# A change to a kernel

A Trainium2 kernel in Tile for eight cores. Each change is traced through the code before it is run; then its result is given, and at the end why.

## The inputs

From the reference program:

~~~python
kernel_name = 'mk_seq_preln_d1_jaxref_r4_8b9ab8'
~~~

The reference program's inputs, by name, type and shape, before any split over the cores:

~~~text
L0_attn_x: bfloat16 [2, 1024, 512]
L0_attn_Wq: bfloat16 [512, 64]
L0_attn_Wk: bfloat16 [512, 64]
L0_attn_Wv: bfloat16 [512, 128]
L0_attn_Wo: bfloat16 [128, 512]
L0_attn_Wb: bfloat16 [512, 64]
L0_attn_bb: bfloat16 [64]
L0_attn_Wd: bfloat16 [512, 64]
L0_attn_bd: bfloat16 [64]
L0_ffn_w1: bfloat16 [1408, 512]
L0_ffn_w2: bfloat16 [1408, 512]
L0_ffn_w3: bfloat16 [512, 1408]
~~~

## The kernel

This version passes the check below.

~~~python
import numpy as np
import ml_dtypes
from concourse import mybir
import concourse.bass as bass
from concourse.libnrt import PhysicalAddress, get_dma_mask_from_physical, logical_to_physical_core_id
A = mybir.AluOpType
F = mybir.ActivationFunctionType
ET = mybir.EngineType
BF = mybir.dt.bfloat16
F32 = mybir.dt.float32
F16 = mybir.dt.float16
I16 = mybir.dt.int16
U16 = mybir.dt.uint16
ALL8 = ("core_a", "core_b", "hbm")
EPS_LN = 1e-5
EPS_Q = 1e-8
NW = 1408 * 512
LEV = [64, 32, 16, 8, 4]
NLEV = len(LEV)
NCOL = 9
def input_shard_spec():
    return {
        "L0_attn_x": ("core_a", ("core_b", "hbm"), None),
        "L0_ffn_w1": (ALL8, None),
        "L0_ffn_w2": (ALL8, None),
        "L0_ffn_w3": (ALL8, None),
    }
def _tables():
    C = 128
    r = np.arange(C)[:, None]
    t = np.arange(C)[None, :]
    M = np.zeros((C, NCOL + 1, C), np.float32)
    M[:, 0] = -1.0 * (r <= t)
    for i, b in enumerate(LEV):
        mid = t // (2 * b) * 2 * b + b
        M[:, 1 + i] = -1.0 * np.where(t < mid, (r > t) & (r < mid), (r >= mid) & (r <= t))
    for j in range(3):
        M[:, 6 + j] = -1.0 * ((r <= t) & (r > 4 * (t // 4) + j))
    M[:, 9] = -1.0 * (r > t)
    mask = np.zeros((C, 3, C), np.float32)
    s = np.arange(C)[:, None]
    mask[:, 0] = (s // 4 == t // 4) & (s <= t)
    for i, b in ((1, 4), (2, 8)):
        mask[:, i] = (s // (2 * b) == t // (2 * b)) & (s % (2 * b) < b) & (t % (2 * b) >= b)
    return M.reshape(C, -1), mask.reshape(C, -1)
def kernel(tc, ins, outs):
    nc = tc.nc
    out = outs[0]
    G8 = [list(range(8))]
    x = ins["L0_attn_x"]
    M_np, mask_np = _tables()
    mt_d = nc.inline_tensor(M_np.astype(np.float16), name="mt")
    mk_d = nc.inline_tensor(mask_np.astype(np.float16), name="mk")
    id_d = nc.inline_tensor(np.eye(128, dtype=np.float32).astype(ml_dtypes.bfloat16), name="ident")
    cm_np = np.zeros((8, 128, 5), np.float32)
    for c in range(8):
        m = [1.0 if j < c % 4 else 0.0 for j in range(3)]
        cm_np[c, :] = [1 - m[1], 1 - m[2], m[0], m[1], m[2]]
    cm_d = nc.inline_tensor(cm_np, name="coremask")
    v, s, pe, gp, sy = nc.vector, nc.scalar, nc.tensor, nc.gpsimd, nc.sync
    with tc.sbuf_pool(name="sb", bufs=1) as sb, tc.psum_pool(name="ps", bufs=1) as ps:
        def T(shape, dt, name):
            return sb.tile(shape, dt, name=name)
        def P(tag, shape=None, dt=F32, name=None):
            return ps.tile(shape or [128, 512], dt, name=name or tag, tag=tag)
        MP = [(0, 2), (2, 6), (6, 11)]
        KP = [(0, 6), (6, 11)]
        gall = T([128, 8, 4], F32, "gall")
        sall = T([128, 8, 130], BF, "sall")
        w12all = [T([128, 8, (b - a) * 128], BF, f"w12all{i}") for i, (a, b) in enumerate(MP)]
        w3all = [T([128, 8, (b - a) * 64], BF, f"w3all{i}") for i, (a, b) in enumerate(KP)]
        land = [T([128, 8, 512], BF, "land0"), T([128, 8, 256], BF, "land1"), T([128, 8, 256], BF, "land2")]
        shared = [gall, sall] + w12all + w3all + land
        with tc.collective(replica_groups=G8, shared_outs=[t[:] for t in shared], sems=13) as cc, \
                tc.manual_schedule(engines={ET.PE, ET.Activation, ET.DVE, ET.SP, ET.Pool}):
            sem = iter(cc.sems)
            def bcast(dst, src):
                h = next(sem)
                inc = cc.remote_dma_broadcast_einops(dst[:], src, remote_sem=h, repeat="R p f -> S p R f")
                cc.wait_inc(h, inc, acquire=[dst[:]])
            s.preload_act_table_set("natural_log_exp_and_others")
            x_sb = T([128, 2, 512], BF, "x_sb")
            W3 = T([128, 3, 4, 64], BF, "W3")
            Wv = T([128, 4, 128], BF, "Wv")
            Wq = T([128, 4, 64], BF, "Wq")
            stage = T([128, 4, 64], BF, "stage_wb")
            v4 = lambda nm: ins[nm][:, :].rearrange("(p a) k -> p a k", a=4)
            w12 = [T([88, 2, 512], BF, f"w{i}s") for i in (1, 2)]
            w3s = T([64, 1408], BF, "w3s")
            Mt = T([128, 1280], F16, "Mt")
            mk = T([128, 384], F16, "mk")
            wo = T([128, 512], BF, "wo")
            cm = T([128, 5], F32, "cm")
            ident = T([128, 128], BF, "ident_sb")
            brow = T([128, 128], BF, "brow")
            bst = T([1, 64], BF, "bst")
            bdc = T([128, 1], BF, "bdc")
            top = T([128, 128], BF, "top")
            sy.dma_start(out=x_sb[:, 0, :], in_=x[0, 0:128, :])
            sy.dma_start(out=stage[:], in_=v4("L0_attn_Wb"))
            sy.dma_start(out=x_sb[:, 1, :], in_=x[0, 128:256, :])
            sy.dma_start(out=W3[:, 1], in_=v4("L0_attn_Wd"))
            sy.dma_start(out=W3[:, 2], in_=v4("L0_attn_Wk"))
            for i, nm in enumerate(("L0_ffn_w1", "L0_ffn_w2")):
                sy.dma_start(out=w12[i][:], in_=ins[nm][:, :].rearrange("(j p) d -> p j d", j=2))
            sy.dma_start(out=Wv[:], in_=v4("L0_attn_Wv"))
            sy.dma_start(out=w3s[:], in_=ins["L0_ffn_w3"][:, :])
            sy.dma_start(out=Mt[:], in_=mt_d[:, :])
            sy.dma_start(out=Wq[:], in_=v4("L0_attn_Wq"))
            sy.dma_start(out=wo[:], in_=ins["L0_attn_Wo"][:, :])
            pid_sp = sy.partition_id()
            sy.dma_start(out=cm[:], in_=cm_d[bass.ds(pid_sp, 1), :, :].rearrange("o p f -> (o p) f"))
            gp.dma_start(out=ident[:], in_=id_d[:, :])
            gp.dma_start(out=bst[:], in_=ins["L0_attn_bb"][:].rearrange("(o k) -> o k", o=1))
            gp.memset(brow[:], 0.0)
            gp.dma_start(out=brow[0:1, 64:128], in_=ins["L0_attn_bd"][:].rearrange("(o k) -> o k", o=1))
            gp.memset(top[:], 0.0)
            gp.memset(top[0:1, :], 1.0)
            ones = T([128, 128], BF, "ones")
            gp.memset(ones[:], 1.0)
            onesf = T([128, 128], F32, "onesf")
            gp.memset(onesf[:], 1.0)
            neg = T([128, 128], F16, "neg")
            gp.memset(neg[:], -1.0)
            gp.tensor_scalar(out=brow[0:1, 0:64], in0=bst[:], scalar1=-1.0, scalar2=None, op0=A.mult)
            gp.dma_start(out=mk[:], in_=mk_d[:, :])
            for c in range(2):
                gp.dma_start(out=bdc[c * 64:(c + 1) * 64, :], in_=ins["L0_attn_bd"][:].rearrange("(k o) -> k o", o=1))
            kz = T([128, 516], BF, "kz")
            gp.memset(kz[:], 0.0)
            tl = T([128, 2], F32, "tl")
            gp.memset(tl[:], 1.0)
            bdf = T([128, 1], F32, "bdf")
            gp.tensor_copy(bdf[:], bdc[:])
            dmy = T([128, 128], BF, "dmy")
            v.memset(dmy[:], 0.0)
            epst = T([128, 1], F32, "epst")
            v.memset(epst[:], EPS_LN)
            gpart = T([128, 4], F32, "gpart")
            v.memset(gpart[:], 0.0)
            s_send = T([128, 130], BF, "s_send")
            v.memset(s_send[:, 128:130], 0.0)
            pid_v = v.partition_id()
            base_v = (pid_v // 4) * 4
            s.activation(W3[:, 0], stage[:], F.Copy, scale=-1.0)
            def fill(dst, n):
                for _ in range(n):
                    pe.matmul(dst[:, 0:128], lhsT=dmy[:], rhs=dmy[:], start=True, stop=True)
            fill(P("b4", name="DM"), 37)
            def stats(src, tag):
                st = T([128, 6], F32, "st" + tag)
                v.bn_stats(st[:], src)
                mv = T([128, 2], F32, "mv" + tag)
                return lambda: (v.bn_aggr(mv[:], st[:]), mv)[1]
            def rstd(mv, tag):
                lv = T([128, 1], F32, "lv" + tag)
                s.activation(lv[:], mv[:, 1:2], F.Ln, bias=epst[:])
                rs = T([128, 1], F32, "rs" + tag)
                s.activation(rs[:], lv[:], F.Exp, scale=-0.5)
                return rs
            xT = T([128, 4, 256], BF, "xT")
            hx = T([128, 2, 512], BF, "hx")
            tpx = [P("b3", [128, 4, 128], BF, "tpx0"), P("b7", [128, 4, 128], BF, "tpx1")]
            TM = [P(f"b{c}", name=f"TM{c}") for c in range(2)]
            KM = P("b4", name="KM")
            V = P("b2", name="V")
            def xpose(c):
                for a in range(4):
                    pe.transpose(tpx[c][:, a, :], hx[:, c, :].rearrange("p (d a) -> p a d", a=4)[:, a, :], ident[:])
            def proj(c):
                cs = slice(c * 128, (c + 1) * 128)
                for a in range(4):
                    pe.matmul(TM[c][:, 0:192], lhsT=xT[:, a, cs], rhs=W3[:, :, a, :], start=(a == 0), stop=False)
                pe.matmul(TM[c][:, 0:128], lhsT=top[:], rhs=brow[:], start=False, stop=True)
            def projv(c):
                cs = slice(c * 128, (c + 1) * 128)
                for a in range(4):
                    pe.matmul(V[:, c * 128:(c + 1) * 128], lhsT=xT[:, a, cs], rhs=Wv[:, a, :], start=(a == 0), stop=(a == 3))
            def projk(c, g, w):
                cs = slice(c * 128, (c + 1) * 128)
                o = (KM if g else V)[c * 64:(c + 1) * 64, g * 128:(g + 1) * 128]
                for a in range(4):
                    pe.matmul(o, lhsT=w[:, a, :], rhs=xT[:, a, cs], start=(a == 0), stop=(a == 3))
            def apply(dst, src, mv, rs):
                v.tensor_scalar(out=dst, in0=src, scalar1=mv[:, 0:1], scalar2=rs[:], op0=A.subtract, op1=A.mult)
            ab = T([88, 2, 1024], BF, "ab")
            ab3 = T([64, 1408], BF, "ab3")
            def absw(dst, src):
                v.tensor_scalar(out=dst.bitcast(U16), in0=src.bitcast(U16), scalar1=0x7FFF, scalar2=None, op0=A.bitwise_and)
            raw12 = T([128, 1408], BF, "raw12")
            tpw = {}
            def wpose(i, mm=(0, 11), kk=range(4)):
                if i < 2:
                    if i not in tpw:
                        tpw[i] = P(f"b{5 + i}", [128, 4, 176], BF, f"tpw{i}")
                    tp = tpw[i]
                    for k in kk:
                        for j in range(2):
                            pe.transpose(tp[:, k, j * 88:(j + 1) * 88], w12[i][:, j, k * 128:(k + 1) * 128], ident[0:88, 0:88])
                else:
                    if 2 not in tpw:
                        tpw[2] = P("b6", [128, 11, 64], BF, "tpw3")
                    tp = tpw[2]
                    for m in range(*mm):
                        pe.transpose(tp[:, m, :], w3s[:, m:1408:11], ident[0:64, 0:64])
            def wevac(i, p, f):
                a, b = MP[p]
                o = raw12[:, a * 128:b * 128].rearrange("p (q m w k) -> p w k q m", q=16, w=2, k=4)[:, i]
                f(o, tpw[i][:].rearrange("p k (q m) -> p k q m", m=11)[:, :, :, a:b])
            e = T([128, 2, 128], F32, "e")
            u = T([128, 2, 128], F32, "u")
            l = T([128, 2, 128], F32, "l")
            L = T([128, 2, 64], F16, "L")
            Lf = L[:].rearrange("p c k -> p (c k)")
            dtm = T([128, 2, 64], F32, "dtm")
            dk = T([128, 2, 64], F32, "dk")
            vsb = T([128, 2, 128], BF, "vsb")
            ek = T([128, 128], F32, "ek")
            uk = T([128, 128], F32, "uk")
            lk = T([128, 128], F32, "lk")
            def sp_u(dst, src):
                v.tensor_scalar(out=dst, in0=src, scalar1=1e18, scalar2=1.0, op0=A.min, op1=A.add)
            def sp_L(c):
                v.scalar_tensor_tensor(out=L[:, c], in0=TM[c][:, 0:64], scalar=6.0e4, in1=l[:, c, 0:64], op0=A.min, op1=A.max)
            def sp_d(c):
                v.tensor_tensor(out=dtm[:, c], in0=TM[c][:, 64:128], in1=l[:, c, 64:128], op=A.max)
            f0 = stats(x_sb[:, 0], "a0")
            mv0 = f0()
            f1 = stats(x_sb[:, 1], "a1")
            rs0 = rstd(mv0, "a0")
            mv1 = f1()
            rs1 = rstd(mv1, "a1")
            xc = T([128, 2, 512], BF, "xc")
            def centre(c, mv):
                v.tensor_scalar(out=xc[:, c], in0=x_sb[:, c], scalar1=mv[:, 0:1], scalar2=None, op0=A.subtract)
            apply(hx[:, 0], x_sb[:, 0], mv0, rs0)
            centre(0, mv0)
            xpose(0)
            wpose(0, kk=(0, 1))
            apply(hx[:, 1], x_sb[:, 1], mv1, rs1)
            xpose(1)
            wpose(0, kk=(2, 3))
            v.tensor_copy(xT[:, :, 0:128], tpx[0][:])
            v.tensor_copy(xT[:, :, 128:256], tpx[1][:])
            absw(ab[:, 0], w12[0][:].rearrange("p j d -> p (j d)"))
            absw(ab3[:, 0:704], w3s[:, 0:704])
            wevac(0, 0, s.copy)
            wevac(0, 1, s.copy)
            GP = P("b3", name="GP")
            def magsum(i):
                src, n, k1 = (ab[:, i], 88, 8) if i < 2 else (ab3, 64, 11)
                for k in range(k1):
                    pe.matmul(GP[:, i:i + 1], lhsT=src[:, k * 128:(k + 1) * 128], rhs=ones[0:n, 0:1], start=(k == 0), stop=(k == k1 - 1))
            proj(0)
            proj(1)
            s.activation(e[:, 0], TM[0][:, 0:128], F.Exp)
            s.activation(e[:, 1], TM[1][:, 0:128], F.Exp)
            projv(0)
            projv(1)
            sp_u(u[:, 0], e[:, 0])
            s.activation(l[:, 0], u[:, 0], F.Ln)
            sp_u(u[:, 1], e[:, 1])
            s.activation(l[:, 1], u[:, 1], F.Ln)
            for c in range(2):
                projk(c, 2, W3[:, 1])
            wpose(1)
            sp_L(0)
            absw(ab[:, 1], w12[1][:].rearrange("p j d -> p (j d)"))
            sp_L(1)
            s.copy(vsb[:], V[:, 0:256].rearrange("p (c d) -> p c d", c=2))
            wevac(0, 2, s.copy)
            sp_d(0)
            sp_d(1)
            for c in range(2):
                v.tensor_tensor(out=dk[:, c], in0=TM[c][:, 128:192], in1=dtm[:, c], op=A.mult)
            gp.tensor_scalar(out=xc[:, 1], in0=x_sb[:, 1], scalar1=mv1[:, 0:1], scalar2=None, op0=A.subtract)
            sfx = Mt[:, 1152:1280]
            SU = P("b7", name="SU")
            pe.matmul(SU[:, 64:128], lhsT=sfx, rhs=L[:, 1, :], start=True, stop=True)
            pe.matmul(SU[:, 128:192], lhsT=sfx, rhs=L[:, 0, :], start=True, stop=True)
            pe.matmul(SU[:, 0:64], lhsT=sfx, rhs=L[:, 0, :], start=True, stop=False)
            pe.matmul(SU[:, 0:64], lhsT=neg[:], rhs=L[:, 1, :], start=False, stop=True)
            for h in range(2):
                hs = slice(h * 64, h * 64 + 64)
                pe.matmul(SU[hs, 192:193], lhsT=L[:, 0, :], rhs=neg[:, 0:1], start=True, stop=False)
                pe.matmul(SU[hs, 192:193], lhsT=L[:, 1, :], rhs=neg[:, 0:1], start=False, stop=True)
            pe.matmul(SU[64:128, 193:194], lhsT=L[:, 0, :], rhs=neg[:, 0:1], start=True, stop=True)
            DA = P("b5", name="DA")
            pe.matmul(DA[:], lhsT=Lf, rhs=Mt[:, 512:1024], start=True, stop=True)
            es = T([128, 192], F32, "es")
            s.activation(es[:], SU[:, 0:192], F.Exp)
            s.activation(ek[:], KM[:, 256:384], F.Exp, bias=bdf[:])
            for c in range(2):
                projk(c, 1, W3[:, 2])
            s.activation(s_send[:, 128:129], SU[:, 192:193], F.Exp)
            s.activation(tl[64:128, 0:1], SU[64:128, 193:194], F.Exp)
            E = T([128, NCOL, 128], BF, "E")
            Ef = E[:].rearrange("p n t -> p (n t)")
            ks = T([128, 192], BF, "ks")
            v.tensor_tensor(out=ks[:, 0:128], in0=es[:, 0:128], in1=dk[:].rearrange("p c k -> p (c k)"), op=A.mult)
            v.tensor_tensor(out=ks[:, 128:192], in0=es[:, 128:192], in1=dk[:, 0], op=A.mult)
            sp_u(uk[:], ek[:])
            s.activation(lk[:], uk[:], F.Ln)
            s.activation(Ef[:, 512:1024], DA[:], F.Exp)
            absw(ab3[:, 704:1408], w3s[:, 704:1408])
            ST = P("b1", name="ST")
            for h in range(2):
                hs = slice(h * 64, h * 64 + 64)
                for c in range(2):
                    pe.matmul(ST[hs, 0:128], lhsT=ks[:, c * 64:(c + 1) * 64], rhs=vsb[:, c, :], start=(c == 0), stop=(c == 1))
            pe.matmul(ST[64:128, 128:256], lhsT=ks[:, 128:192], rhs=vsb[:, 0, :], start=True, stop=True)
            for c in range(2):
                projk(c, 0, Wq)
            DB = P("b0", name="DB")
            pe.matmul(DB[:], lhsT=Lf, rhs=Mt[:, 0:512], start=True, stop=True)
            qb = T([128, 128], BF, "qb")
            s.copy(qb[:], V[:, 0:128])
            for i in range(3):
                magsum(i)
            dkm = T([128, 128], F32, "dkm")
            dkb = T([128, 128], BF, "dkb")
            v.tensor_copy(s_send[:, 0:128], ST[:, 0:128])
            bcast(sall, s_send[:])
            v.scalar_tensor_tensor(out=dkm[:], in0=KM[:, 256:384], scalar=bdf[:], in1=lk[:], op0=A.add, op1=A.max)
            GD = P("b7", name="GD")
            GA = GD[:, 0:32]
            pe.matmul(GD[:, 128:256], lhsT=Lf, rhs=Mt[:, 1024:1152], start=True, stop=True)
            s.activation(Ef[:, 1024:1152], GD[:, 128:256], F.Exp)
            s.activation(Ef[:, 0:512], DB[:], F.Exp)
            for p in range(3):
                wevac(1, p, s.copy)
            v.tensor_copy(gpart[:, 0:3], GP[:, 0:3])
            bcast(gall, gpart[:])
            v.tensor_tensor(out=dkb[:], in0=KM[:, 128:256], in1=dkm[:], op=A.mult)
            pe.matmul(GA, lhsT=onesf[:], rhs=gall[:].rearrange("p r f -> p (r f)"), start=True, stop=True)
            gam = T([128, 4], F32, "gam")
            inv = T([128, 4], F32, "inv")
            v.tensor_copy(kz[:].rearrange("p (j s) -> p j s", s=129)[:, :, 0:128:4], dkb[:].rearrange("p (t j) -> p j t", j=4))
            raw3 = T([128, 704], BF, "raw3")
            SC, OT, Y = {}, {}, {}
            for c in range(2):
                SC[c] = P("b3" if c else "b5", name=f"SC{c}")
            Q = T([128, NCOL, 128], BF, "Q")
            K = T([128, NLEV, 128], BF, "K")
            def qmul(a, b):
                v.tensor_tensor(out=Q[:, a:b], in0=E[:, a:b], in1=qb[:].unsqueeze(1).to_broadcast([128, b - a, 128]), op=A.mult)
            def kmul(a, b):
                v.tensor_tensor(out=K[:, a:b], in0=E[:, 1 + a:1 + b], in1=dkb[:].unsqueeze(1).to_broadcast([128, b - a, 128]), op=A.mult)
            cp = T([128, 3], F32, "cp")
            gp.tensor_scalar(out=cp[:], in0=cm[:, 2:5], scalar1=tl[:, 0:1], scalar2=None, op0=A.mult)
            gp.tensor_tensor(out=Q[:, 8], in0=E[:, 8], in1=qb[:], op=A.mult)
            qmul(4, 8)
            v.tensor_reduce(out=gam[:], in_=GA.rearrange("p (r f) -> p f r", r=8), axis=mybir.AxisListType.X, op=A.add)
            kmul(3, 5)
            v.tensor_scalar(out=inv[:], in0=gam[:], scalar1=1.0 / NW, scalar2=EPS_Q, op0=A.mult, op1=A.add)
            qmul(1, 4)
            v.reciprocal(inv[:], inv[:])
            gp.tensor_tensor(out=Q[:, 0], in0=E[:, 0], in1=qb[:], op=A.mult)
            kmul(0, 3)
            q12 = T([128, 176, 2, 4], I16, "q12")
            q3 = T([128, 704], I16, "q3")
            s12 = T([128, 1408], BF, "s12")
            s3 = T([128, 704], BF, "s3")
            r12 = raw12[:].rearrange("p (i w k) -> p i w k", w=2, k=4)
            q12f = q12[:].rearrange("p i w k -> p (i w k)")
            am = T([128, 2, 512], BF, "am")
            def score_a():
                for j in range(4):
                    for c in range(2):
                        rows = slice(c * 64, (c + 1) * 64)
                        rhs = qb[rows, :] if j == 3 else Q[rows, 6 + j, :]
                        pe.matmul(SC[c][:, 0:128], lhsT=kz[rows, j * 128:(j + 1) * 128], rhs=rhs, start=(j == 0), stop=(j == 3))
                for i, li in ((1, 4), (2, 3)):
                    for c in range(2):
                        rows = slice(c * 64, (c + 1) * 64)
                        pe.matmul(SC[c][:, i * 128:(i + 1) * 128], lhsT=K[rows, li, :], rhs=Q[rows, 1 + li, :], start=True, stop=True)
            def score_b(c):
                rows = slice(c * 64, (c + 1) * 64)
                S = SC[c]
                for li in range(3):
                    b = LEV[li]
                    for p0 in range(0, 128, 2 * b):
                        pe.matmul(S[p0:p0 + b, 384 + p0 + b:384 + p0 + 2 * b], lhsT=K[rows, li, p0:p0 + b], rhs=Q[rows, 1 + li, p0 + b:p0 + 2 * b], start=True, stop=True)
            def attend(c, lo, hi):
                o = OT[c][:, 0:128]
                for i in range(lo, hi):
                    pe.matmul(o, lhsT=vsb[:, c, :], rhs=am[:, c, i * 128:(i + 1) * 128], start=(i == 0), stop=False)
            Qw = T([128, 3, 128], BF, "Qw")
            def incoming(c):
                rows = slice(c * 64, (c + 1) * 64)
                o = OT[c][:, 0:128]
                for j in (2, 1, 0):
                    pe.matmul(o, lhsT=Sl[rows, j, :], rhs=Qw[rows, j], start=False, stop=(j == 0))
            oT = T([128, 256], BF, "oT")
            yT = T([128, 2, 4, 128], BF, "yT")
            sq = T([128, 2, 4, 128], BF, "sq")
            rb = T([128, 2, 128], F32, "rb")
            rl = T([128, 2, 128], F32, "rl")
            x2T = T([128, 2, 4, 128], BF, "x2T")
            ysb = T([128, 2, 512], F32, "ysb")
            YT, SS = {}, {}
            def centred_x(c, h):
                b = (("b5", "b6") if c else ("b4", "b1"))[h]
                YT.setdefault(c, {})[h] = P(b, [128, 2, 128], F32, f"YT{c}{b}")
                for a in (2 * h, 2 * h + 1):
                    pe.matmul(YT[c][a // 2][:, a % 2], lhsT=xc[:, c, a * 128:(a + 1) * 128], rhs=ident[:], start=(a % 2 == 0), stop=False)
            def centred_o(c):
                for a in range(4):
                    pe.matmul(YT[c][a // 2][:, a % 2], lhsT=woc[:, a * 128:(a + 1) * 128], rhs=oT[:, c * 128:(c + 1) * 128], start=False, stop=(a % 2 == 1))
            def sq_out(c, h):
                s.activation(sq[:, c, 2 * h:2 * h + 2], YT[c][h][:], F.Square)
                v.tensor_copy(yT[:, c, 2 - 2 * h:4 - 2 * h], YT[c][1 - h][:])
            def sumsq(c):
                SS[c] = P("b3", [128, 128], F32, f"SS{c}")
                for a in range(4):
                    pe.matmul(SS[c][:], lhsT=ones[:], rhs=sq[:, c, a], start=(a == 0), stop=(a == 3))
            def rstd_y(c):
                s.activation(rl[:, c], SS[c][:], F.Ln, scale=1.0 / 512, bias=epst[:])
                s.activation(rb[:, c], rl[:, c], F.Exp, scale=-0.5)
            def scale_y(c):
                v.tensor_tensor(out=x2T[:, c], in0=yT[:, c], in1=rb[:, c].unsqueeze(1).to_broadcast([128, 4, 128]), op=A.mult)
            def rows_x(c):
                Y[c] = P("b7", name=f"Y{c}")
                pe.matmul(Y[c][:], lhsT=ident[:], rhs=x_sb[:, c, :], start=True, stop=False)
            def rows_o(c):
                pe.matmul(Y[c][:], lhsT=oT[:, c * 128:(c + 1) * 128], rhs=wo[:], start=False, stop=True)
            def quant_v(p):
                a, b = MP[p][0] * 16, MP[p][1] * 16
                for w in range(2):
                    v.tensor_scalar(out=q12[:, a:b, w, :], in0=r12[:, a:b, w, :], scalar1=inv[:, w:w + 1], scalar2=1.0, op0=A.mult, op1=A.min)
                quant_b(p)
            def quant_a(p):
                a, b = MP[p][0] * 16, MP[p][1] * 16
                for w in range(2):
                    s.activation(q12[:, a:b, w, :], r12[:, a:b, w, :], F.Copy, scale=inv[:, w:w + 1])
            def quant_b(p):
                a, b = MP[p][0] * 128, MP[p][1] * 128
                v.tensor_scalar(out=s12[:, a:b], in0=q12f[:, a:b], scalar1=1.0, scalar2=-1.0, op0=A.min, op1=A.max)
                bcast(w12all[p], s12[:, a:b])
            wpose(2)
            quant_a(0)
            S0 = T([128, 128], BF, "S0")
            s.copy(S0[64:128], ST[64:128, 128:256])
            s.copy(raw3[:], tpw[2][:].rearrange("p m h -> p (m h)"))
            wom = T([128, 1], F32, "wom")
            woj = T([128, 512], BF, "woj")
            woc = T([128, 512], BF, "woc")
            rows_x(0)
            for c in range(2):
                fill(SC[c][:, 384:512], 1)
            score_a()
            score_b(0)
            score_b(1)
            centred_x(0, 0)
            centred_x(0, 1)
            tt = T([128, 2], F32, "tt")
            cw = T([128, 2], F32, "cw")
            Sl = T([128, 3, 128], BF, "Sl")
            quant_b(0)
            v.tensor_tensor(out=tt[:], in0=sall[:, bass.ds(base_v + 1, 2), 128], in1=cm[:, 0:2], op=A.max)
            gp.tensor_scalar(out=cw[:], in0=cp[:, 0:2], scalar1=tt[:, 1:2], scalar2=None, op0=A.mult)
            gp.tensor_scalar(out=Qw[:, 0], in0=Q[:, 0], scalar1=cw[:, 0:1], scalar2=tt[:, 0:1], op0=A.mult, op1=A.mult)
            s.activation(Qw[:, 2], Q[:, 0], F.Copy, scale=cp[:, 2:3])
            s.activation(woj[:], wo[:], F.Copy, scale=1.0 / 512, accum_out=wom[:])
            v.tensor_tensor(out=am[:, 0, 0:384], in0=SC[0][:, 0:384], in1=mk[:], op=A.mult)
            s.copy(am[:, 0, 384:512], SC[0][:, 384:512])
            s.activation(Qw[:, 1], Q[:, 0], F.Copy, scale=cw[:, 1:2])
            v.tensor_copy(Sl[:], sall[:, bass.ds(base_v, 3), 0:128])
            v.tensor_tensor(out=am[:, 1, 0:384], in0=SC[1][:, 0:384], in1=mk[:], op=A.mult)
            s.copy(am[:, 1, 384:512], SC[1][:, 384:512])
            v.tensor_scalar(out=woc[:], in0=wo[:], scalar1=wom[:], scalar2=None, op0=A.subtract)
            OT[0] = P("b2", name="OT0")
            attend(0, 0, 4)
            centred_x(1, 1)
            incoming(0)
            OT[1] = P("b0", name="OT1")
            attend(1, 0, 4)
            s.copy(oT[:, 0:128], OT[0][:, 0:128])
            quant_v(1)
            centred_o(0)
            pe.matmul(OT[1][:, 0:128], lhsT=S0[64:128], rhs=Q[64:128, 0, :], start=False, stop=False)
            incoming(1)
            centred_x(1, 0)
            sq_out(0, 0)
            s.copy(oT[:, 128:256], OT[1][:, 0:128])
            sq_out(0, 1)
            quant_v(2)
            v.tensor_scalar(out=q3[:], in0=raw3[:], scalar1=inv[:, 2:3], scalar2=1.0, op0=A.mult, op1=A.min)
            rows_o(0)
            sumsq(0)
            rstd_y(0)
            centred_o(1)
            sq_out(1, 0)
            sq_out(1, 1)
            scale_y(0)
            hid = T([128, 2, 11, 128], BF, "hid")
            GR = [(0, 2), (2, 4), (4, 6), (6, 8), (8, 10), (10, 11)]
            XB = [4, 1, 5, 6, 2]
            xn = [0]
            def up(c, g, raw=False):
                m0, m1 = GR[g]
                n = m1 - m0
                X = P(f"b{XB[xn[0] % 5]}", [128, 2, 2, 128], F32, f"X{c}_{g}")
                xn[0] += 1
                for w in range(2):
                    for m in range(m0, m1):
                        pi = [i for i, (a, b) in enumerate(MP) if a <= m < b][0]
                        st8 = (MP[pi][1] - MP[pi][0]) * 8
                        wv = w12all[pi][:].rearrange("p r f -> p (r f)").rearrange("p (c s) -> p s c", s=st8)
                        for k in range(4):
                            pe.matmul(X[:, w, m - m0, :], lhsT=wv[:, (m - MP[pi][0]) * 8 + w * 4 + k, :], rhs=(yT if raw else x2T)[:, c, k, :], start=(k == 0), stop=(k == 3))
                return X
            def gate(c, g, X, raw=False):
                m0, m1 = GR[g]
                n = m1 - m0
                sg = sb.tile([128, 2, 128], F32, name="sg", tag="sg", bufs=3)
                s.activation(sg[:, 0:n], X[:, 0, 0:n], F.Sigmoid)
                (gp if raw else v).tensor_tensor(out=hid[:, c, m0:m1, :], in0=X[:, 1, 0:n], in1=sg[:, 0:n], op=A.mult)
            def scaled(c, X):
                Xs = sb.tile([128, 2, 2, 128], F32, name="Xs", tag="Xs", bufs=4)
                v.tensor_tensor(out=Xs[:], in0=X[:], in1=rb[:, c].unsqueeze(1).unsqueeze(1).to_broadcast([128, 2, 2, 128]), op=A.mult)
                return Xs
            def down(c, d0, d1, m0=0, m1=11):
                for m in range(m0, m1):
                    pi = [i for i, (a, b) in enumerate(KP) if a <= m < b][0]
                    wv = w3all[pi][:].rearrange("p r (m d) -> p m r d", d=64)
                    pe.matmul(Z[c, d0][:, d0 * 64:d1 * 64], lhsT=hid[:, c, m, :], rhs=wv[:, m - KP[pi][0], d0:d1], start=(m == 0), stop=(m == 10))
            def settle(c, d0, d1):
                v.tensor_tensor(out=zsb[:, c, d0:d1], in0=Z[c, d0 // 64][:, d0:d1], in1=ysb[:, c, d0:d1], op=A.add)
            zsb = T([128, 2, 512], BF, "zsb")
            Z = {}
            X = up(0, 0, True)
            sumsq(1)
            rstd_y(1)
            s.preload_act_table_set("sigmoid_and_others")
            s.copy(ysb[:, 0], Y[0][:])
            Xs = [scaled(0, X)]
            v.tensor_scalar(out=s3[:], in0=q3[:], scalar1=-1.0, scalar2=None, op0=A.max)
            for i in range(len(KP)):
                bcast(w3all[i], s3[:, KP[i][0] * 64:KP[i][1] * 64])
            X = up(1, 0, True)
            Xs.append(scaled(1, X))
            scale_y(1)
            gate(0, 0, Xs[0], True)
            gate(1, 0, Xs[1], True)
            for c, g in ((0, 1), (0, 2), (1, 1), (0, 3), (0, 4), (0, 5)):
                gate(c, g, up(c, g))
                if (c, g) == (1, 1):
                    Y[1] = P("b0", name="Y1")
                    pe.matmul(Y[1][:], lhsT=oT[:, 128:256], rhs=wo[:], start=True, stop=True)
                    v.tensor_tensor(out=ysb[:, 1], in0=Y[1][:], in1=x_sb[:, 1], op=A.add)
            Z[0, 0] = P("b3", name="Z0")
            down(0, 0, 8)
            settle(0, 0, 512)
            for g in range(2, 6):
                gate(1, g, up(1, g))
            pieces = [(0, 0, 512, 1), (1, 0, 256, 2), (1, 256, 512, 2)]
            for i, b in enumerate(("b0", "b7", "b3", "b2")):
                Z[1, 2 * i] = P(b, name=f"Z1{i}")
            down(1, 0, 2, 0, 8)
            down(1, 2, 4, 0, 8)
            down(1, 0, 2, 8, 11)
            settle(1, 0, 128)
            down(1, 2, 4, 8, 11)
            settle(1, 128, 256)
            for i in (2, 3):
                down(1, 2 * i, 2 * i + 2)
                settle(1, 128 * i, 128 * i + 128)
            psem = list(sem)[:6]
            ov = out[:, :, :].rearrange("b t d -> (b t) d").rearrange("(r c p) d -> c p r d", c=2, p=128)
            for arm in tc.SwitchCoreId([ET.Pool, ET.SP], n=128):
                r = arm.logical % 8
                phys = [logical_to_physical_core_id(arm.logical - r + q, arm.node_id_4, trn_type="TRN2") for q in range(8)]
                masks = [get_dma_mask_from_physical(p, phys[0]) for p in phys]
                pa = PhysicalAddress.from_phys(phys[0], node_id=arm.node_id_4)
                for i, (c, d0, d1, n) in enumerate(pieces):
                    w = (d1 - d0) // n
                    for p in range(0, d1 - d0 if r else 0, w):
                        cc.remote_dma(land[i][:, r, p:p + w], zsb[:, c, d0 + p:d0 + p + w], remote_sem=psem[2 * i + (r >= 4)], pid=pa.pnc, routing_id=pa.rid, dma_engine_mask=masks[r])
                    if not r:
                        sy.dma_start(out=ov[c][:, 0, d0:d1], in_=zsb[:, c, d0:d1])
                        for h, (a, b) in enumerate(((1, 4), (4, 8))):
                            cc.wait_inc(psem[2 * i + h], n * sum(bin(masks[q]).count("1") for q in range(a, b)), acquire=[land[i][:, a:b]])
                            sy.dma_start(out=ov[c][:, a:b, d0:d1], in_=land[i][:, a:b])
~~~

## The check

Each version is built for the chip and then run in the instruction-level simulator with its race detector on. The run must end, and the outputs must be finite and agree with the reference within bounds. A version can fail by a data race, a semaphore race, a deadlock, NaN or inf, wrong values, a read of memory that it has not written, or a refusal by the build. The simulator fills memory that was never written with NaN and refuses most reads of bytes that still belong to an earlier tile. Tile gives a tile its slot at its first write; tiles of one tag take their slots in the order in which the code first writes them, while other ready work may be reordered; a deadlock over slots is found when the kernel is built.

## Change 1, to the kernel above

~~~diff
--- before.py
+++ after.py
@@ -189,12 +189,10 @@
                 v.tensor_scalar(out=dst.bitcast(U16), in0=src.bitcast(U16), scalar1=0x7FFF, scalar2=None, op0=A.bitwise_and)
             raw12 = T([128, 1408], BF, "raw12")
             tpw = {}
-            def wpose(i, mm=(0, 11), kk=range(4)):
+            def wpose(i, mm=(0, 11)):
                 if i < 2:
-                    if i not in tpw:
-                        tpw[i] = P(f"b{5 + i}", [128, 4, 176], BF, f"tpw{i}")
-                    tp = tpw[i]
-                    for k in kk:
+                    tp = tpw[i] = P(f"b{5 + i}", [128, 4, 176], BF, f"tpw{i}")
+                    for k in range(4):
                         for j in range(2):
                             pe.transpose(tp[:, k, j * 88:(j + 1) * 88], w12[i][:, j, k * 128:(k + 1) * 128], ident[0:88, 0:88])
                 else:
@@ -236,23 +234,26 @@
             apply(hx[:, 0], x_sb[:, 0], mv0, rs0)
             centre(0, mv0)
             xpose(0)
-            wpose(0, kk=(0, 1))
+            wpose(0)
             apply(hx[:, 1], x_sb[:, 1], mv1, rs1)
             xpose(1)
-            wpose(0, kk=(2, 3))
-            v.tensor_copy(xT[:, :, 0:128], tpx[0][:])
-            v.tensor_copy(xT[:, :, 128:256], tpx[1][:])
+            wpose(1)
             absw(ab[:, 0], w12[0][:].rearrange("p j d -> p (j d)"))
-            absw(ab3[:, 0:704], w3s[:, 0:704])
-            wevac(0, 0, s.copy)
-            wevac(0, 1, s.copy)
+            s.copy(xT[:, :, 0:128], tpx[0][:])
+            absw(ab[:, 1], w12[1][:].rearrange("p j d -> p (j d)"))
             GP = P("b3", name="GP")
             def magsum(i):
                 src, n, k1 = (ab[:, i], 88, 8) if i < 2 else (ab3, 64, 11)
                 for k in range(k1):
                     pe.matmul(GP[:, i:i + 1], lhsT=src[:, k * 128:(k + 1) * 128], rhs=ones[0:n, 0:1], start=(k == 0), stop=(k == k1 - 1))
+            v.tensor_copy(xT[:, :, 128:256], tpx[1][:])
             proj(0)
             proj(1)
+            for p in range(3):
+                wevac(0, p, s.copy)
+            wevac(1, 0, s.copy)
+            absw(ab3[:], w3s[:])
+            centre(1, mv1)
             s.activation(e[:, 0], TM[0][:, 0:128], F.Exp)
             s.activation(e[:, 1], TM[1][:, 0:128], F.Exp)
             projv(0)
@@ -263,17 +264,17 @@
             s.activation(l[:, 1], u[:, 1], F.Ln)
             for c in range(2):
                 projk(c, 2, W3[:, 1])
-            wpose(1)
             sp_L(0)
-            absw(ab[:, 1], w12[1][:].rearrange("p j d -> p (j d)"))
             sp_L(1)
             s.copy(vsb[:], V[:, 0:256].rearrange("p (c d) -> p c d", c=2))
-            wevac(0, 2, s.copy)
+            magsum(0)
+            magsum(1)
             sp_d(0)
             sp_d(1)
+            s.activation(ek[:], KM[:, 256:384], F.Exp, bias=bdf[:])
+            wevac(1, 1, s.copy)
             for c in range(2):
                 v.tensor_tensor(out=dk[:, c], in0=TM[c][:, 128:192], in1=dtm[:, c], op=A.mult)
-            gp.tensor_scalar(out=xc[:, 1], in0=x_sb[:, 1], scalar1=mv1[:, 0:1], scalar2=None, op0=A.subtract)
             sfx = Mt[:, 1152:1280]
             SU = P("b7", name="SU")
             pe.matmul(SU[:, 64:128], lhsT=sfx, rhs=L[:, 1, :], start=True, stop=True)
@@ -285,24 +286,33 @@
                 pe.matmul(SU[hs, 192:193], lhsT=L[:, 0, :], rhs=neg[:, 0:1], start=True, stop=False)
                 pe.matmul(SU[hs, 192:193], lhsT=L[:, 1, :], rhs=neg[:, 0:1], start=False, stop=True)
             pe.matmul(SU[64:128, 193:194], lhsT=L[:, 0, :], rhs=neg[:, 0:1], start=True, stop=True)
+            magsum(2)
+            sp_u(uk[:], ek[:])
+            v.tensor_copy(gpart[:, 0:3], GP[:, 0:3])
+            bcast(gall, gpart[:])
+            es = T([128, 192], F32, "es")
+            s.activation(es[:], SU[:, 0:192], F.Exp)
+            s.activation(s_send[:, 128:129], SU[:, 192:193], F.Exp)
+            s.activation(tl[64:128, 0:1], SU[64:128, 193:194], F.Exp)
+            s.activation(lk[:], uk[:], F.Ln)
+            wevac(1, 2, s.copy)
+            for c in range(2):
+                projk(c, 1, W3[:, 2])
             DA = P("b5", name="DA")
             pe.matmul(DA[:], lhsT=Lf, rhs=Mt[:, 512:1024], start=True, stop=True)
-            es = T([128, 192], F32, "es")
-            s.activation(es[:], SU[:, 0:192], F.Exp)
-            s.activation(ek[:], KM[:, 256:384], F.Exp, bias=bdf[:])
-            for c in range(2):
-                projk(c, 1, W3[:, 2])
-            s.activation(s_send[:, 128:129], SU[:, 192:193], F.Exp)
-            s.activation(tl[64:128, 0:1], SU[64:128, 193:194], F.Exp)
-            E = T([128, NCOL, 128], BF, "E")
-            Ef = E[:].rearrange("p n t -> p (n t)")
             ks = T([128, 192], BF, "ks")
             v.tensor_tensor(out=ks[:, 0:128], in0=es[:, 0:128], in1=dk[:].rearrange("p c k -> p (c k)"), op=A.mult)
             v.tensor_tensor(out=ks[:, 128:192], in0=es[:, 128:192], in1=dk[:, 0], op=A.mult)
-            sp_u(uk[:], ek[:])
-            s.activation(lk[:], uk[:], F.Ln)
+            dkm = T([128, 128], F32, "dkm")
+            dkb = T([128, 128], BF, "dkb")
+            v.scalar_tensor_tensor(out=dkm[:], in0=KM[:, 256:384], scalar=bdf[:], in1=lk[:], op0=A.add, op1=A.max)
+            E = T([128, NCOL, 128], BF, "E")
+            Ef = E[:].rearrange("p n t -> p (n t)")
             s.activation(Ef[:, 512:1024], DA[:], F.Exp)
-            absw(ab3[:, 704:1408], w3s[:, 704:1408])
+            wom = T([128, 1], F32, "wom")
+            woj = T([128, 512], BF, "woj")
+            woc = T([128, 512], BF, "woc")
+            s.activation(woj[:], wo[:], F.Copy, scale=1.0 / 512, accum_out=wom[:])
             ST = P("b1", name="ST")
             for h in range(2):
                 hs = slice(h * 64, h * 64 + 64)
@@ -311,31 +321,24 @@
             pe.matmul(ST[64:128, 128:256], lhsT=ks[:, 128:192], rhs=vsb[:, 0, :], start=True, stop=True)
             for c in range(2):
                 projk(c, 0, Wq)
+            GD = P("b7", name="GD")
+            GA = GD[:, 0:32]
+            pe.matmul(GA, lhsT=onesf[:], rhs=gall[:].rearrange("p r f -> p (r f)"), start=True, stop=True)
+            pe.matmul(GD[:, 128:256], lhsT=Lf, rhs=Mt[:, 1024:1152], start=True, stop=True)
             DB = P("b0", name="DB")
             pe.matmul(DB[:], lhsT=Lf, rhs=Mt[:, 0:512], start=True, stop=True)
             qb = T([128, 128], BF, "qb")
             s.copy(qb[:], V[:, 0:128])
-            for i in range(3):
-                magsum(i)
-            dkm = T([128, 128], F32, "dkm")
-            dkb = T([128, 128], BF, "dkb")
             v.tensor_copy(s_send[:, 0:128], ST[:, 0:128])
             bcast(sall, s_send[:])
-            v.scalar_tensor_tensor(out=dkm[:], in0=KM[:, 256:384], scalar=bdf[:], in1=lk[:], op0=A.add, op1=A.max)
-            GD = P("b7", name="GD")
-            GA = GD[:, 0:32]
-            pe.matmul(GD[:, 128:256], lhsT=Lf, rhs=Mt[:, 1024:1152], start=True, stop=True)
+            v.tensor_tensor(out=dkb[:], in0=KM[:, 128:256], in1=dkm[:], op=A.mult)
+            wpose(2)
+            gam = T([128, 4], F32, "gam")
+            inv = T([128, 4], F32, "inv")
+            v.tensor_reduce(out=gam[:], in_=GA.rearrange("p (r f) -> p f r", r=8), axis=mybir.AxisListType.X, op=A.add)
+            v.tensor_copy(kz[:].rearrange("p (j s) -> p j s", s=129)[:, :, 0:128:4], dkb[:].rearrange("p (t j) -> p j t", j=4))
             s.activation(Ef[:, 1024:1152], GD[:, 128:256], F.Exp)
             s.activation(Ef[:, 0:512], DB[:], F.Exp)
-            for p in range(3):
-                wevac(1, p, s.copy)
-            v.tensor_copy(gpart[:, 0:3], GP[:, 0:3])
-            bcast(gall, gpart[:])
-            v.tensor_tensor(out=dkb[:], in0=KM[:, 128:256], in1=dkm[:], op=A.mult)
-            pe.matmul(GA, lhsT=onesf[:], rhs=gall[:].rearrange("p r f -> p (r f)"), start=True, stop=True)
-            gam = T([128, 4], F32, "gam")
-            inv = T([128, 4], F32, "inv")
-            v.tensor_copy(kz[:].rearrange("p (j s) -> p j s", s=129)[:, :, 0:128:4], dkb[:].rearrange("p (t j) -> p j t", j=4))
             raw3 = T([128, 704], BF, "raw3")
             SC, OT, Y = {}, {}, {}
             for c in range(2):
@@ -348,13 +351,12 @@
                 v.tensor_tensor(out=K[:, a:b], in0=E[:, 1 + a:1 + b], in1=dkb[:].unsqueeze(1).to_broadcast([128, b - a, 128]), op=A.mult)
             cp = T([128, 3], F32, "cp")
             gp.tensor_scalar(out=cp[:], in0=cm[:, 2:5], scalar1=tl[:, 0:1], scalar2=None, op0=A.mult)
+            v.tensor_scalar(out=inv[:], in0=gam[:], scalar1=1.0 / NW, scalar2=EPS_Q, op0=A.mult, op1=A.add)
             gp.tensor_tensor(out=Q[:, 8], in0=E[:, 8], in1=qb[:], op=A.mult)
             qmul(4, 8)
-            v.tensor_reduce(out=gam[:], in_=GA.rearrange("p (r f) -> p f r", r=8), axis=mybir.AxisListType.X, op=A.add)
+            v.reciprocal(inv[:], inv[:])
             kmul(3, 5)
-            v.tensor_scalar(out=inv[:], in0=gam[:], scalar1=1.0 / NW, scalar2=EPS_Q, op0=A.mult, op1=A.add)
             qmul(1, 4)
-            v.reciprocal(inv[:], inv[:])
             gp.tensor_tensor(out=Q[:, 0], in0=E[:, 0], in1=qb[:], op=A.mult)
             kmul(0, 3)
             q12 = T([128, 176, 2, 4], I16, "q12")
@@ -437,18 +439,14 @@
                 a, b = MP[p][0] * 128, MP[p][1] * 128
                 v.tensor_scalar(out=s12[:, a:b], in0=q12f[:, a:b], scalar1=1.0, scalar2=-1.0, op0=A.min, op1=A.max)
                 bcast(w12all[p], s12[:, a:b])
-            wpose(2)
             quant_a(0)
             S0 = T([128, 128], BF, "S0")
             s.copy(S0[64:128], ST[64:128, 128:256])
             s.copy(raw3[:], tpw[2][:].rearrange("p m h -> p (m h)"))
-            wom = T([128, 1], F32, "wom")
-            woj = T([128, 512], BF, "woj")
-            woc = T([128, 512], BF, "woc")
-            rows_x(0)
             for c in range(2):
                 fill(SC[c][:, 384:512], 1)
             score_a()
+            rows_x(0)
             score_b(0)
             score_b(1)
             centred_x(0, 0)
@@ -461,7 +459,6 @@
             gp.tensor_scalar(out=cw[:], in0=cp[:, 0:2], scalar1=tt[:, 1:2], scalar2=None, op0=A.mult)
             gp.tensor_scalar(out=Qw[:, 0], in0=Q[:, 0], scalar1=cw[:, 0:1], scalar2=tt[:, 0:1], op0=A.mult, op1=A.mult)
             s.activation(Qw[:, 2], Q[:, 0], F.Copy, scale=cp[:, 2:3])
-            s.activation(woj[:], wo[:], F.Copy, scale=1.0 / 512, accum_out=wom[:])
             v.tensor_tensor(out=am[:, 0, 0:384], in0=SC[0][:, 0:384], in1=mk[:], op=A.mult)
             s.copy(am[:, 0, 384:512], SC[0][:, 384:512])
             s.activation(Qw[:, 1], Q[:, 0], F.Copy, scale=cw[:, 1:2])
~~~

### Trace

1. Hunks, in order.
   - H1: `wpose` loses `kk`; tpw0 is tag b5 and tpw1 is tag b6, each [128,4,176] bf16.
   - H2: both weight transposes come early. xT half 0 moves to ScalarE and half 1 stays on VectorE. `absw` covers ab[:,1] and all of ab3 early. `wevac(0,0..2)` and `wevac(1,0)` follow proj. `centre(1, mv1)` appears.
   - H3: `magsum(0)`, `magsum(1)` (GP, b3), `ek` and `wevac(1,1)` come earlier; the Pool write of xc[:,1] goes.
   - H4: `magsum(2)`, gpart and the gall broadcast move before DA. es, s_send, tl, lk, `wevac(1,2)`, dkm and the wom/woj block move.
   - H5: GA is now the first write of GD (b7), before DB. `wpose(2)` (b6), gam and kz move earlier.
   - H6: the inv arithmetic moves between the Q/K products.
   - H7: `rows_x(0)` (b7) goes after `score_a`.
   - H8: the old woj line is removed.

2. Names. Does any caller still pass `kk`? Both calls with it were replaced, and `wpose(2)` uses the default `mm`. es, dkm, dkb, wom, woj, woc, gam and inv each have one definition, ahead of first use. `centre` is defined right after `xc`, and mv1 is set by `mv1 = f1()`. E and Ef are made before the `Ef[:, 512:1024]` write. No name is unbound.

3. Tag b3: tpx0, GP, SC1. tpx0's only reader is now `s.copy(xT[:, :, 0:128], tpx[0][:])`. GP's first write is `magsum(0)`, well after it. GP's last reader is `v.tensor_copy(gpart[:, 0:3], GP[:, 0:3])`; SC1 is first written by `fill`, much later. No reader of an old tile sits behind its successor's first write.

4. Tag b7: tpx1, SU, GD, Y0. tpx1 ends at `v.tensor_copy(xT[:, :, 128:256], tpx[1][:])`, before SU. SU's readers are es (0:192), s_send (192:193) and tl (193:194), all on ScalarE and all traced before the GA matmul. GD's readers are `tensor_reduce` and `Ef[:, 1024:1152]`; `rows_x(0)` comes after both. For the tiles named, the tag closes on those lines.

5. Tags b5 and b6. tpw0 is read by three `wevac(0,p)` before DA's matmul, and DA by one Exp before SC0's `fill`. tpw1 must be drained before `wpose(2)` writes tpw3 in b6: `wevac(1, 0)` stands after proj, `wevac(1, 1)` after ek, `wevac(1, 2)` after lk, and all three precede `wpose(2)`. The ranges (0,2),(2,6),(6,11) cover all eleven m, so raw12 is fully written. tpw3 ends at `s.copy(raw3[:], ...)`, before `centred_x(1, 1)` takes b6.

6. Tags b0, b1, b2, b4. TM0 and TM1 are last read by the dk products, before DB and ST. V[:,0:256] is copied to vsb before `projk(c, 0, Wq)` overwrites columns 0:128. KM holds delta keys at 256:384 and keys at 128:256; does the later `projk(c, 1, ...)` with start=True hurt columns 256:384, which dkm reads afterwards? The Trainium skill's PSUM page says the first-matmul flag clears the bits of the bank and not its data, and the group at 256:384 is already closed. dkm therefore reads intact values.

7. Accumulation groups in GP and GD. magsum 0 and 1 run 8 trips each (k=0 start, k=7 stop) into columns 0 and 1; magsum 2 runs 11 into column 2. SU matmuls fall between, in another bank. Each group closes before the next opens in GP. In GD, GA (0:32) is one start/stop matmul, then 128:256 is another. The second clears bits only, so GA's sums survive for `tensor_reduce`. K=88 and K=64 operands both start at partition 0 and share row strips, so they are not separate row tiles.

8. Same-bank access by two engines. VectorE's gam read and ScalarE's Exp of GD meet in b7, and PE writes 128:256 after GA. Tile orders same-bank pairs of one tensor on different engines, in traced order: PE, PE, gam, Exp. KM's pairs go likewise: ek, `projk(c,1)`, dkm, dkb.

9. Can engines wait in a circle? Every moved read must have its producer earlier in the trace.
   - PE stops at GA until gall has arrived from eight cores.
   - gall needs gpart, which needs `magsum(0..2)`, all on PE before GA.
   - On VectorE the gpart copy sits behind `sp_u(uk[:], ek[:])`. ek needs KM from `projk(c, 2, ...)`, earlier on PE.
   - ScalarE before ek does `wevac(1,0)` and vsb, whose inputs are already issued.

   Each core sends gall before it needs a peer's, so no cross-core cycle forms.

10. Broadcast order. gall now takes the first semaphore and sall the second, on every core alike. The total stays 2+3+2=7, leaving 6 of 13 for `psem`. Could a blocking wait for gall hold up sall's send? If so, it still ends, because gall's senders depend on nothing from sall. No semaphore is shared between the two.
   - s_send columns 128:130 come from a memset, then the Exp at 128, and 0:128 from ST, all before the second `bcast`.

11. New operands. The ScalarE copy of tpx0 reads bf16 PSUM, which the engine may do at element alignment, and writes SBUF. `absw(ab3[:], w3s[:])` is [64,1408] on both sides with the w3s load issued earlier. `centre(1, mv1)` on VectorE fills the same xc[:,1] bytes that Pool filled; its readers `centred_x(1, ·)` come far later. `wo` for woj comes from its load at the top, and wom's reader `woc` is later still.

12. Values in H5 and H6. gpart column 3 is zeroed by memset, so gam[3]=0 and inv[3]=1/EPS_Q, finite and unused. inv order remains gam, multiply-add, reciprocal, then `quant_a(0)`. kz is written after dkb, and its zeros come from Pool's memset. `raw12` part 0 is written by `wevac(0,0)` and `wevac(1,0)` before `quant_a(0)`.

13. H7. `rows_x(0)` opens a group in Y0 left open until `rows_o(0)`. Between them nothing else writes b7, so its bits stay. score_a and score_b write b5 and b3 only.

14. Weighing. The riskiest new access is tpw3 taking b6 while tpw1 might still be read; `wevac(1, 2, s.copy)` ahead of `wpose(2)` closes it. The earlier PE wait on gall is next, closed by `magsum(2)` and the gpart copy standing before it. Whether the broadcast helper's waits hold an engine is not printed, a small residual risk. The change is a consistent reordering, and a pass is forecast.

Verdict before the run: it passes the check (chance of passing: 90 in 100).

### Result

The version passed the check.

## Why change 1 passed

A near version deadlocked:

~~~text
concourse.bass_interp.DeadlockException: Deadlock detected!
Tile Y0_486 (needed by I-487, InstMatmult from kernel.py::422) is waiting for a slot of tag 'b7' of pool 'ps' (bufs=1); all of that tag's slots are held by GD_399.
If the tiles on a line above must be live at the same time, raise bufs= for their tag or give some of them another tag.
Core 0, ins I-488, InstMatmult from kernel.py::148 deadlocked waiting for instruction I-487, InstMatmult from kernel.py::422 to start in instruction I-488
Core 0, ins I-489, InstMatmult from kernel.py::148 deadlocked waiting for instruction I-488, InstMatmult from kernel.py::148 to start in instruction I-489
[cut]
~~~

From that version to this one (the hunks that bear on the fault; 7 others are left out):

~~~diff
--- before.py
+++ after.py
@@ -312,48 +322,42 @@
             for c in range(2):
                 projk(c, 0, Wq)
+            GD = P("b7", name="GD")
+            GA = GD[:, 0:32]
+            pe.matmul(GA, lhsT=onesf[:], rhs=gall[:].rearrange("p r f -> p (r f)"), start=True, stop=True)
+            pe.matmul(GD[:, 128:256], lhsT=Lf, rhs=Mt[:, 1024:1152], start=True, stop=True)
             DB = P("b0", name="DB")
             pe.matmul(DB[:], lhsT=Lf, rhs=Mt[:, 0:512], start=True, stop=True)
             qb = T([128, 128], BF, "qb")
-            s.copy(s_send[:, 0:128], ST[:, 0:128])
             s.copy(qb[:], V[:, 0:128])
-            dkm = T([128, 128], F32, "dkm")
-            dkb = T([128, 128], BF, "dkb")
+            v.tensor_copy(s_send[:, 0:128], ST[:, 0:128])
             bcast(sall, s_send[:])
-            v.scalar_tensor_tensor(out=dkm[:], in0=KM[:, 256:384], scalar=bdf[:], in1=lk[:], op0=A.add, op1=A.max)
-            GD = P("b7", name="GD")
-            GA = GD[:, 0:32]
-            pe.matmul(GD[:, 128:256], lhsT=Lf, rhs=Mt[:, 1024:1152], start=True, stop=True)
+            v.tensor_tensor(out=dkb[:], in0=KM[:, 128:256], in1=dkm[:], op=A.mult)
+            wpose(2)
+            gam = T([128, 4], F32, "gam")
+            inv = T([128, 4], F32, "inv")
+            v.tensor_reduce(out=gam[:], in_=GA.rearrange("p (r f) -> p f r", r=8), axis=mybir.AxisListType.X, op=A.add)
+            v.tensor_copy(kz[:].rearrange("p (j s) -> p j s", s=129)[:, :, 0:128:4], dkb[:].rearrange("p (t j) -> p j t", j=4))
             s.activation(Ef[:, 1024:1152], GD[:, 128:256], F.Exp)
             s.activation(Ef[:, 0:512], DB[:], F.Exp)
-            for p in range(3):
-                wevac(1, p, s.copy)
-            magsum(1)
-            fill(P("b2", name="DM3"), 8)
+            raw3 = T([128, 704], BF, "raw3")
+            SC, OT, Y = {}, {}, {}
+            for c in range(2):
+                SC[c] = P("b3" if c else "b5", name=f"SC{c}")
             Q = T([128, NCOL, 128], BF, "Q")
+            K = T([128, NLEV, 128], BF, "K")
             def qmul(a, b):
                 v.tensor_tensor(out=Q[:, a:b], in0=E[:, a:b], in1=qb[:].unsqueeze(1).to_broadcast([128, b - a, 128]), op=A.mult)
-            qmul(4, 8)
-            v.tensor_tensor(out=dkb[:], in0=KM[:, 128:256], in1=dkm[:], op=A.mult)
-            gam = T([128, 4], F32, "gam")
-            inv = T([128, 4], F32, "inv")
-            s.copy(kz[:].rearrange("p (j s) -> p j s", s=129)[:, :, 0:128:4], dkb[:].rearrange("p (t j) -> p j t", j=4))
-            raw3 = T([128, 704], BF, "raw3")
-            SC, OT, Y = {}, {}, {}
-            for c in range(2):
-                SC[c] = P("b3" if c else "b5", name=f"SC{c}")
-            K = T([128, NLEV, 128], BF, "K")
             def kmul(a, b):
                 v.tensor_tensor(out=K[:, a:b], in0=E[:, 1 + a:1 + b], in1=dkb[:].unsqueeze(1).to_broadcast([128, b - a, 128]), op=A.mult)
             cp = T([128, 3], F32, "cp")
             gp.tensor_scalar(out=cp[:], in0=cm[:, 2:5], scalar1=tl[:, 0:1], scalar2=None, op0=A.mult)
+            v.tensor_scalar(out=inv[:], in0=gam[:], scalar1=1.0 / NW, scalar2=EPS_Q, op0=A.mult, op1=A.add)
             gp.tensor_tensor(out=Q[:, 8], in0=E[:, 8], in1=qb[:], op=A.mult)
+            qmul(4, 8)
+            v.reciprocal(inv[:], inv[:])
             kmul(3, 5)
-            absw(ab3[:, 704:1408], w3s[:, 704:1408])
-            magsum(2)
             qmul(1, 4)
             gp.tensor_tensor(out=Q[:, 0], in0=E[:, 0], in1=qb[:], op=A.mult)
             kmul(0, 3)
-            v.tensor_copy(gpart[:, 0:3], GP[:, 0:3])
-            bcast(gall, gpart[:])
             q12 = T([128, 176, 2, 4], I16, "q12")
             q3 = T([128, 704], I16, "q3")
@@ -436,36 +440,27 @@
                 v.tensor_scalar(out=s12[:, a:b], in0=q12f[:, a:b], scalar1=1.0, scalar2=-1.0, op0=A.min, op1=A.max)
                 bcast(w12all[p], s12[:, a:b])
-            wpose(2)
+            quant_a(0)
             S0 = T([128, 128], BF, "S0")
             s.copy(S0[64:128], ST[64:128, 128:256])
             s.copy(raw3[:], tpw[2][:].rearrange("p m h -> p (m h)"))
-            wom = T([128, 1], F32, "wom")
-            woj = T([128, 512], BF, "woj")
-            woc = T([128, 512], BF, "woc")
-            rows_x(0)
             for c in range(2):
                 fill(SC[c][:, 384:512], 1)
             score_a()
+            rows_x(0)
             score_b(0)
             score_b(1)
             centred_x(0, 0)
             centred_x(0, 1)
-            pe.matmul(GA, lhsT=onesf[:], rhs=gall[:].rearrange("p r f -> p (r f)"), start=True, stop=True)
-            v.tensor_reduce(out=gam[:], in_=GA.rearrange("p (r f) -> p f r", r=8), axis=mybir.AxisListType.X, op=A.add)
-            v.tensor_scalar(out=inv[:], in0=gam[:], scalar1=1.0 / NW, scalar2=EPS_Q, op0=A.mult, op1=A.add)
-            v.reciprocal(inv[:], inv[:])
-            quant_a(0)
             tt = T([128, 2], F32, "tt")
             cw = T([128, 2], F32, "cw")
             Sl = T([128, 3, 128], BF, "Sl")
+            quant_b(0)
             v.tensor_tensor(out=tt[:], in0=sall[:, bass.ds(base_v + 1, 2), 128], in1=cm[:, 0:2], op=A.max)
             gp.tensor_scalar(out=cw[:], in0=cp[:, 0:2], scalar1=tt[:, 1:2], scalar2=None, op0=A.mult)
             gp.tensor_scalar(out=Qw[:, 0], in0=Q[:, 0], scalar1=cw[:, 0:1], scalar2=tt[:, 0:1], op0=A.mult, op1=A.mult)
             s.activation(Qw[:, 2], Q[:, 0], F.Copy, scale=cp[:, 2:3])
-            s.activation(woj[:], wo[:], F.Copy, scale=1.0 / 512, accum_out=wom[:])
             v.tensor_tensor(out=am[:, 0, 0:384], in0=SC[0][:, 0:384], in1=mk[:], op=A.mult)
             s.copy(am[:, 0, 384:512], SC[0][:, 384:512])
             s.activation(Qw[:, 1], Q[:, 0], F.Copy, scale=cw[:, 1:2])
-            quant_b(0)
             v.tensor_copy(Sl[:], sall[:, bass.ds(base_v, 3), 0:128])
             v.tensor_tensor(out=am[:, 1, 0:384], in0=SC[1][:, 0:384], in1=mk[:], op=A.mult)
~~~

The place most easily broken is tag b7, one slot shared in turn by tpx1, SU, GD, Y0 and, near the end, Z11. `rows_x(0)` is Y0's first write, so it starts only once every access of GD is done.

Here `pe.matmul(GA, lhsT=onesf[:], ...)` opens GD. Its readers, the `tensor_reduce` into gam and the Exp into `Ef[:, 1024:1152]`, are also traced before `rows_x(0)`. Nothing GD still needs stands behind Y0 on PE.

In the near version `GA = GD[:, 0:32]` was declared early, but its matmul and the gam reduce came after `rows_x(0)`, both `score_b` calls and `centred_x`. PE is under `manual_schedule`, so it keeps the written order: I-487 waited for GD to be released, and GD waited for a matmul queued behind I-487. The message names exactly this: Y0_486 waits for a slot of 'b7', held by GD_399. I-488 and I-489, likely the two `fill` matmuls, only queue behind it.

Moving `rows_x(0)` after `score_a()` is not what saves this version: the passing kernel keeps it earlier, and there GA and the reduce also precede it. The rule comes from the message together with the stated slot rule and the manual schedule: with one slot per tag and the written order kept, a tile's last access must not be queued behind its successor's first write.

On a chip. No chip run of this version is shown, and a pass in the simulator leaves that open.

The trace in hindsight. Step 4 decided it: SU's readers precede GA, and GD's two readers precede `rows_x(0)`. Recounted: 2+3+2=7 semaphores of 13, leaving 6; 8, 8 and 11 magsum trips; three `wevac(1, p)` before `wpose(2)`. Step 14 ranked b6 as the riskiest place, while the near run broke on b7, which step 4 had already closed. Steps 10 and 14 left the helper's waits open. That doubt is settled by the tool rule rather than the run alone: `cc.wait_inc` by default executes nothing, and later accesses of the acquired buffer wait, so the wait for gall cannot by itself hold up sall's send.

To carry over. When PE work is reordered under a manual schedule with one slot per tag, check that every write and read of a tile, late-used slices such as GA included, is traced before the first write of the next tile of that tag.
